# A change to a kernel

A Trainium2 kernel in raw Bass. Each change is traced through the code before it is run; then its result is given, and at the end why.

## The inputs

The reference program's inputs, by name, type and shape:

~~~text
L0_attn_x: float32 [4, 1024, 128]
L0_attn_norm_w: float32 [128]
L0_attn_norm_b: float32 [128]
L0_attn_W_in: float32 [256, 128]
L0_attn_b_in: float32 [256]
L0_attn_A: float32 [256, 16]
L0_attn_B_ssm: float32 [256, 16]
L0_attn_C_ssm: float32 [256, 16]
L0_attn_W_out: float32 [128, 256]
L0_attn_b_out: float32 [128]
L0_ffn_in_proj_w: float32 [384, 128]
L0_ffn_in_proj_b: float32 [384]
L0_ffn_out_proj_w: float32 [128, 128]
L0_ffn_out_proj_b: float32 [128]
L0_ffn_ln1_g: float32 [128]
L0_ffn_ln1_b: float32 [128]
L0_ffn_ln2_g: float32 [128]
L0_ffn_ln2_b: float32 [128]
L0_ffn_w_group: float32 [128, 4]
L0_ffn_b_group: float32 [4]
L0_ffn_w_expert: float32 [4, 128, 2]
L0_ffn_b_expert: float32 [4, 2]
L0_ffn_w1: float32 [8, 128, 256]
L0_ffn_b1: float32 [8, 256]
L0_ffn_w2: float32 [8, 256, 128]
L0_ffn_b2: float32 [8, 128]
L1_attn_W_kv_down: float32 [128, 128]
L1_attn_W_k_up: float32 [128, 128]
L1_attn_W_v_up: float32 [128, 128]
L1_attn_W_q: float32 [128, 128]
L1_attn_W_q_rope: float32 [128, 32]
L1_attn_W_k_rope: float32 [128, 32]
L1_attn_W_o: float32 [128, 128]
L1_ffn_ln1_w: float32 [128]
L1_ffn_ln1_b: float32 [128]
L1_ffn_w_qkv: float32 [128, 384]
L1_ffn_w_proj: float32 [128, 128]
L1_ffn_ln2_w: float32 [128]
L1_ffn_ln2_b: float32 [128]
L1_ffn_gate_w: float32 [128, 8]
L1_ffn_gate_b: float32 [8]
L1_ffn_w1: float32 [8, 128, 512]
L1_ffn_w2: float32 [8, 512, 128]
~~~

## The kernel

This version passes the check below. Parts that the changes do not touch are left out, as marked.

~~~python
from contextlib import ExitStack
import numpy as np
import concourse.bass as bass
from concourse import mybir
F32 = mybir.dt.float32
BF16 = mybir.dt.bfloat16
ACT = mybir.ActivationFunctionType
ALU = mybir.AluOpType
AX = mybir.AxisListType
B, S, D = 4, 1024, 128
NT = 32
TB = 8
H, HD = 16, 8
UNITS = B * H
EPS = 1e-5
NEG = -1.0e30
class Tok:
    def __init__(self, eng):
        self.eng, self.need, self.sem, self.val = eng, False, None, 0
class Queues:
    ENG = ("tensor", "scalar", "vector", "gpsimd", "sync")
    def __init__(self, nc, ctx):
        self.nc, self.ctx = nc, ctx
        self.q = {e: [] for e in self.ENG}
        self.last = {e: None for e in self.ENG}
        self.dma_n = {}
        self.dma_sems = {}
        self.dma_open = []
    def op(self, eng, fn, *waits):
        t = Tok(eng)
        self.q[eng].append((self.flat(waits), fn, t))
        self.last[eng] = t
        return t
    def pe(self, fn, *w):
        return self.op("tensor", fn, *w)
    def act(self, fn, *w):
        return self.op("scalar", fn, *w)
    def dve(self, fn, *w):
        return self.op("vector", fn, *w)
    def pool(self, fn, *w):
        return self.op("gpsimd", fn, *w)
    def flat(self, waits):
        out = []
        for w in waits:
            if isinstance(w, Tok):
                w.need = True
                out.append(w)
            elif w:
                out.extend(self.flat(w))
        return out
    def dma(self, stream, dst, src, *waits, eng="sync"):
        n = self.dma_n.get(stream, 0)
        self.dma_n[stream] = n + 1
        if stream not in self.dma_sems:
            self.dma_sems[stream] = self.ctx.enter_context(self.nc.semaphore("d_" + stream))
        t = Tok("dma")
        t.need, t.sem, t.val = True, self.dma_sems[stream], 16 * (n + 1)
        self.q[eng].append((self.flat(waits), lambda e: e.dma_start(dst, src), t))
        self.dma_open.append(t)
        return t
    def barrier(self, *extra):
        ends = [self.last[e] for e in ("tensor", "scalar", "vector", "gpsimd") if self.last[e] is not None]
        for e in self.ENG:
            self.q[e].append((self.flat([ends, extra]), None, None))
        return ends
    def finish(self, toks):
        self.q["sync"].append((self.flat([toks]), None, None))
    def emit(self, block):
        for e in ("tensor", "scalar", "vector", "gpsimd"):
            sem = self.ctx.enter_context(self.nc.semaphore("s_" + e))
# ... lines 71 to 75 left out
        def program(name):
            def run(eng):
                seen = {}
                for waits, fn, t in self.q[name]:
                    best = {}
                    for w in waits:
                        if w.val > best.get(id(w.sem), (None, 0))[1]:
                            best[id(w.sem)] = (w.sem, w.val)
                    for k, (s, v) in best.items():
                        if seen.get(k, 0) < v:
                            eng.wait_ge(s, v)
                            seen[k] = v
                    if fn is None:
                        continue
                    ins = fn(eng)
                    if t.eng == "dma":
                        ins.then_inc(t.sem, 16)
                    elif t.need:
                        ins.then_inc(t.sem, 1)
            return run
        block.tensor(program("tensor"))
        block.scalar(program("scalar"))
        block.vector(program("vector"))
        block.gpsimd(program("gpsimd"))
        block.sync(program("sync"))
class Bank:
    def __init__(self, t):
        self.t, self.free = t, None
def build(nc, ins, out):
    with ExitStack() as ctx:
        q = Queues(nc, ctx)
        def sb(name, shape, dt=F32):
            return ctx.enter_context(nc.sbuf_tensor(name, shape, dt))
        X = sb("X", [128, NT, 128])
        Z = sb("Z", [128, NT, 128])
        W = sb("W", [128, NT, 128])
        ZT = sb("ZT", [128, NT * 128])
        VP = sb("VP", [128, NT, 168])
        PB = sb("PB", [128, 12, 512])
        NB = 4
        RK = sb("RK", [128, NB, 4, 1024], BF16)
        W1 = sb("W1", [128, 8 * 512])
        W2 = sb("W2", [128, 8 * 4 * 128])
        OS = sb("OS", [128, 2, 512])
        WT = sb("WT", [128, 1920])
        identf = sb("identf", [128, 128])
        identb = sb("identb", [128, 128], BF16)
        maskb = sb("maskb", [128, 384], BF16)
        sel = sb("sel", [128, 18])
        bc = sb("bc", [128, 6, 128])
        cols = sb("cols", [128, 40])
        st = sb("st", [128, NT, 6])
        mv = sb("mv", [128, NT, 2])
        rs = sb("rs", [128, 4, NT])
        small = sb("small", [128, 4, 64])
        nms = sb("nms", [24, 4, 128], BF16)
        gs = sb("gs", [128, 14, NT * 8])
        ctt = OS[0:8, :, :]
        b2s = sb("b2s", [8, 128])
        bank = [Bank(ctx.enter_context(nc.psum_tensor(f"bank{i}", [128, 512], F32))) for i in range(8)]
        QD = nc.dram_tensor("q_parts", (B, 5, 128, 1024), BF16, kind="Internal").ap()
        KD = nc.dram_tensor("k_parts", (B, 5, 128, 1024), BF16, kind="Internal").ap()
        RQD = nc.dram_tensor("rq_parts", (B, 5, 32, 1024), BF16, kind="Internal").ap()
        RKD = nc.dram_tensor("rk_parts", (B, 5, 32, 1024), BF16, kind="Internal").ap()
        def load(stream, dst, src, *w, eng="sync"):
            return q.dma(stream, dst, src, *w, eng=eng)
        xin = ins["x"].rearrange("(t p) d -> p t d", p=128)
        tx = [q.dma("x%d" % b, X[:, 8 * b:8 * b + 8, :], xin[:, 8 * b:8 * b + 8, :]) for b in range(B)]
        t_cols = load("c_cols", cols[:, :], ins["cols"], eng="scalar")
        t_idf = load("c_idf", identf[:, :], ins["identf"], eng="scalar")
        t_idb = load("c_idb", identb[:, :], ins["identb"], eng="scalar")
        t_mask = load("c_mask", maskb[:, :], ins["maskb"], eng="scalar")
        t_sel = load("c_sel", sel[:, :], ins["sel"], eng="scalar")
        t_bc = load("c_bc", bc[:, :, :], ins["rows"].partition_broadcast(128), eng="scalar")
        wssm = WT[:, 0:1280]
        t_ws = load("c_ws", wssm, ins["w_ssm"], eng="scalar")
        def ln_stats(src, b, *w):
            lo, hi = 8 * b, 8 * b + 8
            a = [q.dve(lambda e, t=t: e.bn_stats(st[:, t, :], src[:, t, :]), *w) for t in range(lo, hi)]
            g = [q.dve(lambda e, t=t: e.bn_aggr(mv[:, t, :], st[:, t, :]), a[t - lo]) for t in range(lo, hi)]
            ve, sd, r, n = (rs[:, i, lo:hi] for i in range(4))
            t1 = q.dve(lambda e: e.tensor_scalar(ve, mv[:, lo:hi, 1], EPS, None, ALU.add), g[-1])
            t2 = q.act(lambda e: e.activation(sd, ve, ACT.Sqrt), t1)
            t3 = q.dve(lambda e: e.reciprocal(r, sd), t2)
            t4 = q.dve(lambda e: e.tensor_tensor(n, r, r, ALU.mult), t3)
            t5 = q.dve(lambda e: e.tensor_tensor(n, n, ve, ALU.mult), t4)
            t6 = q.dve(lambda e: e.tensor_scalar(n, n, -0.5, 1.5, ALU.mult, ALU.add), t5)
            return q.dve(lambda e: e.tensor_tensor(r, r, n, ALU.mult), t6)
        def ln_apply(dst, src, b, t_r):
            for t in range(8 * b, 8 * b + 8):
                k = q.dve(lambda e, t=t: e.tensor_scalar(dst[:, t, :], src[:, t, :], mv[:, t, 0:1], rs[:, 2, t:t + 1],
                                                         ALU.subtract, ALU.mult), t_r)
            return k
        def transposed(src, b, t_src, dst, scale=None, bias=None, pair=(6, 7)):
            toks = []
            for c in range(2 * b, 2 * b + 2):
                bk = bank[pair[c % 2]]
                for j in range(4):
                    p = q.pe(lambda e, j=j, c=c, bk=bk: e.transpose(bk.t[:, 128 * j:128 * j + 128], src[:, 4 * c + j, :],
                                                                    identf[:, :]), t_src, bk.free, t_idf)
                o = dst[:, 512 * c:512 * c + 512]
                if scale is None:
                    bk.free = q.act(lambda e, o=o, bk=bk: e.activation(o, bk.t[:, :], ACT.Copy), p)
                else:
# ... lines 180 to 257 left out
        t_vz = q.pool(lambda e: e.memset(VP[:, :, 144:168], 0.0))
        VH = VP[:, :, 0:144].rearrange("p t (h c) -> p t h c", c=9)
        t_vo = q.pool(lambda e: e.memset(VH[:, :, :, 8:9], 1.0))
        def attention(layer, wq, wk, wv, qb, kb, vb, wrope, t_w, t_zt):
# ... lines 262 to 305 left out
            for c in range(8):
# ... lines 307 to 312 left out
                if causal:
                    b0, b1 = bank[4], bank[5]
                    p0 = q.pe(lambda e, c=c: e.matmul(b0.t[0:64, :], wrope[0], ZT[:, 512 * c:512 * c + 512], start=True,
                                                      stop=True), b0.free)
                    p1 = q.pe(lambda e, c=c: e.matmul(b1.t[0:64, :], wrope[1], ZT[:, 512 * c:512 * c + 512], start=True,
                                                      stop=True), b1.free)
                    def rot(x, prev, c=c, p0=p0, p1=p1):
                        o = 512 * (c % 2)
                        m0 = q.dve(lambda e: e.tensor_tensor(x, b0.t[0:64, :], W1[0:64, o:o + 512], ALU.mult), p0, prev, t_w)
                        y = OS2[0:64, :]
                        m1 = q.dve(lambda e: e.tensor_tensor(y, b1.t[0:64, :], W1[0:64, 1024 + o:1536 + o], ALU.mult), p1)
                        b0.free, b1.free = m0, m1
                        return q.dve(lambda e: e.tensor_tensor(x, x, y, ALU.add), m1)
                    parts((b0, p0), 64, None, [(RQD, 0, 32, q_seq), (RKD, 32, 32, k_seq)], c, rot)
                bkk = bank[6 + c % 2]
                for j in range(4):
                    p = q.pe(lambda e, bkk=bkk, c=c, j=j: e.matmul(bkk.t[:, 128 * j:128 * j + 128],
                                                                   ZT[:, 512 * c + 128 * j:512 * c + 128 * j + 128], wv,
                                                                   start=True, stop=True), bkk.free)
                o = VH[:, 4 * c:4 * c + 4, :, 0:8]
                i0 = bkk.t[:, :].rearrange("p (t h c) -> p t h c", t=4, c=8)
                for j in range(4):
                    if vb is None:
                        bkk.free = q.act(lambda e, o=o, i0=i0, j=j: e.activation(o[:, j], i0[:, j], ACT.Copy), p)
                    else:
                        bkk.free = q.dve(lambda e, o=o, i0=i0, j=j: e.tensor_tensor(
                            o[:, j], i0[:, j], vb.rearrange("p (h c) -> p h c", c=8), ALU.add), p, t_bc)
            t_v = bkk.free
            q.barrier(slot_done)
            M0 = 96
            E0 = 104
            t_fill = [q.pool(lambda e, s=s: e.memset(RK[:, s, :, :], 0.0)) for s in range(NB)]
            ones_t = [q.dma("ld%d" % s, RK[M0:M0 + 3, s, 1, :], ins["ones"], t_fill[s]) for s in range(NB)]
            loaded = {}
            mained = {}
            maxed = {}
            def fetch(u):
                s, b, h = u % NB, u // H, u % H
                r = slice(8 * h, 8 * h + 8)
                w = [t_fill[s], ones_t[s], wr[b], mained.get(u - NB)]
                L = []
                def cp(k, row, src):
                    L.append(q.dma("ld%d" % s, RK[row:row + src.shape[0] * src.shape[1], s, k, :], src, w))
                if causal:
                    cp(0, E0, QD[b, 0:3, r, :])
                    cp(1, E0, KD[b, 2:5, r, :])
                    cp(2, E0, QD[b, 2:5, r, :])
                    cp(3, E0, KD[b, 0:3, r, :])
                    if h < NB:
                        cp(0, 0, RQD[b, 0:3])
                        cp(1, 0, RKD[b, 2:5])
                        cp(2, 0, RQD[b, 2:5])
                        cp(3, 0, RKD[b, 0:3])
                else:
                    for i in range(3):
                        cp(0, 24 * i, QD[b, i:i + 3, r, :])
                        cp(1, 24 * i, KD[b, 0:3, r, :])
                if u >= NB:
                    L.append(q.pool(lambda e: e.memset(RK[M0:M0 + 3, s, 0, :], 0.0), mained[u - NB]))
                loaded[u] = L
            if causal:
                mains = [(kt, qh, max(0, 128 * kt - 512 * qh) if kt != 1 else 0) for kt in range(8)
                         for qh in range(kt // 4, 2)]
                maxes = [(qt, kh, min(512, 128 * (qt + 1) - 512 * kh)) for qt in range(8) for kh in range(qt // 4 + 1)]
                t_m2 = q.pool(lambda e: e.memset(small[:, 0:2, 0:16], NEG))
            else:
                mains = [(kt, qh, 0) for kt in range(8) for qh in range(2)]
                maxes = [(qt, kh, 512) for qt in range(8) for kh in range(2)]
                t_m2 = None
            n = len(mains)
            assert len(maxes) == n
            bmain, bmax, bav, bsel = bank[0:3], bank[3:6], bank[6], bank[7]
            btr = bsel
            t_nm = {}
            mcount = [0]
            xcount = [0]
            def max_step(u, i):
                s = u % NB
                qt, kh, wd = maxes[i]
                bkk = bmax[xcount[0] % 3]
                xcount[0] += 1
                diag = causal and kh == qt // 4
                ks = slice(512 * kh, 512 * kh + wd)
                w = loaded[u] if i == 0 else None
                p = q.pe(lambda e: e.matmul(bkk.t[:, 0:wd], RK[:, s, 0, 128 * qt:128 * qt + 128], RK[:, s, 1, ks],
                                            start=True, stop=not diag), bkk.free, w)
                if diag:
                    p = q.pe(lambda e: e.matmul(bkk.t[:, wd - 128:wd], identb[:, :], maskb[:, 0:128], start=False,
                                                stop=True), t_idb, t_mask)
                m2 = small[:, u % 2, 0:16]
                bkk.free = q.dve(lambda e: e.tensor_reduce(m2[:, 2 * qt + kh:2 * qt + kh + 1], bkk.t[:, 0:wd], AX.X,
                                                           ALU.max), p, t_m2)
                if i == n - 1:
                    maxed[u] = bkk.free
            def max_end(u):
                s, k = u % NB, u % 2
                m2 = small[:, k, 0:16]
                nm = small[:, k, 16:24]
                r1 = small[:, k, 24:32]
                pts = small[:, 2 + k, 0:32].bitcast(BF16)
                a = q.dve(lambda e: e.tensor_reduce(nm, m2.rearrange("p (a b) -> p a b", b=2), AX.X, ALU.max, negate=True),
                          maxed[u])
                b_ = q.dve(lambda e: e.tensor_copy(pts[:, 0:8], nm), a)
                c = q.dve(lambda e: e.tensor_tensor(r1, nm, pts[:, 0:8], ALU.subtract), b_)
                d = q.dve(lambda e: e.tensor_copy(pts[:, 8:16], r1), c)
                f = q.dve(lambda e: e.tensor_tensor(pts[:, 16:24], r1, pts[:, 8:16], ALU.subtract), d)
                t_nm[u] = f
            def max_send(u):
                s, k = u % NB, u % 2
                pts = small[:, 2 + k, 0:32].bitcast(BF16)
                tb = btr.t[0:24, 0:64].bitcast(BF16)
                p = q.pe(lambda e: e.transpose(tb, pts[:, 0:24], identb[:, :]), t_nm[u], btr.free, t_idb)
                o = nms[:, u % 4, :]
                btr.free = q.dve(lambda e: e.tensor_copy(o, tb), p, sent.get(u - 4))
                sent[u] = q.dma("nm%d" % (u % 4), RK[M0:M0 + 3, s, 0, :].rearrange("p (t c) -> p t c", t=8), nms[:, u % 4, :],
                                btr.free, loaded[u], maxed[u])
            sent = {}
            t_exp = {}
            t_av = {}
            NPB = 12
            def main_step(u, i):
                s = u % NB
                kt, qh, c0 = mains[i]
                g = u * n + i
                bkk = bmain[g % 3]
                w = sent[u] if i == 0 else None
                qs = slice(512 * qh + c0, 512 * qh + 512)
                diag = causal and (kt // 4 == qh)
                p = q.pe(lambda e: e.matmul(bkk.t[:, c0:512], RK[:, s, 1, 128 * kt:128 * kt + 128], RK[:, s, 0, qs],
                                            start=True, stop=not causal), bkk.free, w)
                if causal:
                    p = q.pe(lambda e: e.matmul(bkk.t[:, c0:512], RK[:, s, 3, 128 * kt:128 * kt + 128],
                                                RK[:, s, 2, qs], start=False, stop=not diag))
                if diag:
                    if kt == 1:
                        p = q.pe(lambda e: e.matmul(bkk.t[:, 0:256], identb[:, :], maskb[:, 128:384], start=False,
                                                    stop=True))
                    else:
                        p = q.pe(lambda e: e.matmul(bkk.t[:, c0:c0 + 128], identb[:, :], maskb[:, 256:384], start=False,
                                                    stop=True))
                if i == n - 1:
                    mained[u] = p
                o = PB[:, g % NPB, c0:512]
                bkk.free = q.act(lambda e: e.activation(o, bkk.t[:, c0:512], ACT.Exp, scale=scale), p,
                                 t_av.get(g - NPB))
                t_exp[g] = bkk.free
            starts = [min(i for i, m in enumerate(mains) if (m[0] % 2, m[1]) == k) for k in ((0, 0), (0, 1), (1, 0), (1, 1))]
            ends = [max(i for i, m in enumerate(mains) if (m[0] % 2, m[1]) == k) for k in ((0, 0), (0, 1), (1, 0), (1, 1))]
            def av_group(gg):
                for g in range(4 * gg, 4 * gg + 4):
                    u, i = g // n, g % n
                    b, h = u // H, u % H
                    kt, qh, c0 = mains[i]
                    j = 2 * (kt % 2) + qh
                    p = q.pe(lambda e, g=g, i=i, b=b, h=h, kt=kt, c0=c0, j=j: e.matmul(
                        bav.t[32 * j:32 * j + 32, c0:512], VP[:, 8 * b + kt, 9 * h:9 * h + 32], PB[:, g % NPB, c0:512],
                        start=(i in starts), stop=(i in ends)), t_exp[g], bav.free, t_v, t_vz, t_vo)
                    t_av[g] = p
                return p
            def out_copy(u, p):
                o = OS[:, u % 2, :]
                bav.free = q.act(lambda e: e.activation(o, bav.t[:, :], ACT.Copy), p, t_os.get(u - 2))
                return bav.free
            t_os = {}
            done_w = {}
            def out_norm(u, t_o):
                b, h = u // H, u % H
                for c in range(4):
                    p = q.pe(lambda e, c=c: e.matmul(bsel.t[:, 18 * c:18 * c + 18], OS[:, u % 2, 128 * c:128 * c + 128],
                                                     sel[:, :], start=True, stop=True), t_o, bsel.free, t_sel)
                t_os[u] = p
                v = bsel.t[:, 0:72].rearrange("p (c f k) -> p c f k", c=4, k=9)
                rc = small[:, u % 2, 32:40].rearrange("p (c f) -> p c f", f=2)
                r = q.dve(lambda e: e.reciprocal(rc, v[:, :, :, 8]), p)
                for f in range(2):
                    wv_ = W[:, 8 * b + 4 * f:8 * b + 4 * f + 4, 8 * h:8 * h + 8]
                    bsel.free = q.dve(lambda e, f=f, wv_=wv_: e.tensor_tensor(
                        wv_, v[:, :, f, 0:8], rc[:, :, f:f + 1].broadcast_to((128, 4, 8)), ALU.mult), r)
                done_w[b] = bsel.free
            LA = 2
            for u in range(3):
                fetch(u)
            pend_o = None
            for u in range(-LA, UNITS + 1):
                for i in range(n):
                    um = u + LA
                    if um < UNITS:
                        max_step(um, i)
                    if 0 <= u < UNITS:
                        main_step(u, i)
                        g = u * n + i
                        if g % 4 == 3 and g >= 7:
                            p = av_group(g // 4 - 1)
                            if (g // 4) % (n // 4) == 0:
                                pend_o = (u - 1, out_copy(u - 1, p))
                    elif u == UNITS and i == 3:
                        p = av_group(UNITS * n // 4 - 1)
                        pend_o = (u - 1, out_copy(u - 1, p))
                    if i == 7 and pend_o is not None:
                        out_norm(*pend_o)
                        pend_o = None
                    if i == 1 and 0 <= um - 1 < UNITS:
                        max_end(um - 1)
                    if i == 4 and 0 <= um - 1 < UNITS:
                        max_send(um - 1)
                nx = u + LA + 1
                if 3 <= nx < UNITS:
                    fetch(nx)
            q.barrier()
            for bkk in bank:
                bkk.free = None
        def project(wo, t_w, resid, dst, bias_row):
            toks = []
            for b in range(B):
                t = transposed(W, b, None, ZT)
                for c in (2 * b, 2 * b + 1):
                    bk = bank[c % 2]
                    for j in range(4):
                        k = 4 * c + j
                        p = q.pe(lambda e, bk=bk, j=j, k=k: e.matmul(bk.t[:, 128 * j:128 * j + 128],
                                                                     ZT[:, 128 * k:128 * k + 128], wo, start=True,
                                                                     stop=True), t, bk.free, t_w)
                    o = dst[:, 4 * c:4 * c + 4, :]
                    r = resid[:, 4 * c:4 * c + 4, :]
                    v = bk.t[:, :].rearrange("p (a b) -> p a b", a=4)
                    bk.free = q.dve(lambda e, o=o, r=r, v=v: e.tensor_tensor(o, r, v, ALU.add), p)
                    last = bk.free
                    if bias_row is not None:
                        last = q.dve(lambda e, o=o: e.tensor_tensor(o, o, bc[:, bias_row:bias_row + 1, :].broadcast_to(
                            (128, 4, 128)), ALU.add), bk.free, t_bc)
                toks.append(last)
            return toks
        def moe(nf, func, t_w, t_c, t_zt, t_ct, has_bias):
            cc = gs[:, 0, :].rearrange("p (t k) -> p t k", k=8)
# ... lines 547 to 608 left out
            return [accs[(c, 3)] for c in range(8)]
        def dv(fn, *w):
            return q.dve(fn, *w)
        gv = [gs[:, i, :] for i in range(14)]
# ... lines 613 to 642 left out
        bk.free = a
        def v3(i, k):
            return gs[:, i, 0:NT * k].rearrange("p (t k) -> p t k", k=k)
        def first_max(lgv, mxi, k, w):
            m = gs[:, mxi + 1, 0:NT]
            a1 = dv(lambda e: e.tensor_reduce(m, lgv, AX.X, ALU.max), w)
            mb = m.unsqueeze(2).broadcast_to((128, NT, k))
            oh = v3(mxi, k)
            a2 = dv(lambda e: e.tensor_tensor(oh, lgv, mb, ALU.is_equal), a1)
            a3 = dv(lambda e: e.tensor_tensor(oh, oh, idx[:, 0:k].unsqueeze(1).broadcast_to((128, NT, k)), ALU.mult), a2, t_idx)
            c = gs[:, mxi + 2, 0:NT]
            a4 = dv(lambda e: e.tensor_reduce(c, oh, AX.X, ALU.max), a3)
            return dv(lambda e: e.tensor_tensor(oh, oh, c.unsqueeze(2).broadcast_to((128, NT, k)), ALU.is_equal), a4), a1
# ... lines 656 to 700 left out
        WF = WT[:, 896:1216]
# ... lines 702 to 743 left out
        bk.free = a
# ... lines 745 to 756 left out
def kernel(**I):
    import numpy as _np
    import ml_dtypes
    import concourse.bacc as _bacc
    from concourse import mybir as _mybir
    from concourse.bass_utils import run_bass_kernel_spmd as _run
    f32 = _np.float32
    I = {k: _np.asarray(v) for k, v in I.items()}
    def chunks(a):
        n = a.shape[0] // 128
        return _np.concatenate([a[128 * c:128 * c + 128] for c in range(n)], axis=1)
    def rep4(a):
        z = _np.zeros((a.shape[0], 16), f32)
        return _np.concatenate([a, z] * 4, axis=1)
    def swap(a):
        return _np.concatenate([a[:, 16:32], a[:, 0:16]], axis=1)
    eye = _np.eye(128, dtype=f32)
    z1 = _np.zeros((128, 1), f32)
    cols = [I["L0_attn_norm_w"][:, None], I["L0_attn_norm_b"][:, None],
            I["L0_attn_b_in"][0:128, None], I["L0_attn_b_in"][128:256, None],
            I["L0_ffn_in_proj_b"][0:128, None], I["L0_ffn_in_proj_b"][128:256, None], z1, z1,
            I["L0_ffn_b1"].reshape(16, 128).T,
            I["L1_ffn_ln1_w"][:, None], I["L1_ffn_ln1_b"][:, None], I["L1_ffn_ln2_w"][:, None], I["L1_ffn_ln2_b"][:, None]]
    cols = _np.concatenate(cols, axis=1)
    cols = _np.concatenate([cols, _np.zeros((128, 40 - cols.shape[1]), f32)], axis=1)
    rows = _np.stack([I["L0_attn_b_out"], I["L0_ffn_in_proj_b"][256:384], I["L0_ffn_out_proj_b"],
                      I["L0_ffn_ln1_g"], I["L0_ffn_ln1_b"], I["L0_ffn_ln2_g"]])
    kk, qq = _np.meshgrid(_np.arange(128), _np.arange(128), indexing="ij")
    m_max = _np.where(qq > kk, NEG, 0.0)
    m_all = _np.full((128, 128), NEG)
    m_main = _np.where(kk > qq, NEG, 0.0)
    mask = _np.concatenate([m_max, m_all, m_main], axis=1).astype(ml_dtypes.bfloat16)
    sel = _np.zeros((128, 18), f32)
    for j in range(4):
        for r in range(9):
            sel[32 * j + r, 9 * (j % 2) + r] = 1.0
    w_ssm = _np.concatenate([chunks(I["L0_attn_W_in"]), chunks(rep4(I["L0_attn_A"])), chunks(rep4(I["L0_attn_B_ssm"])),
                             chunks(rep4(I["L0_attn_C_ssm"])), chunks(I["L0_attn_W_out"].T)], axis=1)
    w_l0 = _np.concatenate([I["L0_ffn_in_proj_w"].T, I["L0_ffn_out_proj_w"].T, I["L0_ffn_w_group"],
                            I["L0_ffn_w_expert"][:, :, 0].T, I["L0_ffn_w_expert"][:, :, 1].T,
                            _np.zeros((128, 116), f32)], axis=1)
    w_l1 = _np.concatenate([I["L1_attn_W_kv_down"].T, I["L1_attn_W_k_up"], I["L1_attn_W_v_up"], I["L1_attn_W_k_rope"],
                            swap(I["L1_attn_W_k_rope"]), I["L1_attn_W_q"], I["L1_attn_W_q_rope"],
                            swap(I["L1_attn_W_q_rope"]), I["L1_attn_W_o"], _np.zeros((128, 128), f32)], axis=1)
    w_l2 = _np.concatenate([I["L1_ffn_w_qkv"], I["L1_ffn_w_proj"], I["L1_ffn_gate_w"]], axis=1)
    inv = (f32(1.0) / _np.power(f32(10000.0), _np.arange(0, 32, 2, dtype=f32) / f32(32))).astype(f32)
    fr = _np.outer(_np.arange(S, dtype=f32), inv).astype(f32).T
    cs, sn = _np.cos(fr), _np.sin(fr)
    rope = _np.concatenate([_np.concatenate([cs, cs, cs, cs]), _np.concatenate([-sn, sn, -sn, sn])], axis=1).astype(f32)
    be = I["L0_ffn_b_expert"]
    arrays = {
        "x": I["L0_attn_x"].reshape(B * S, D), "cols": cols, "rows": rows, "rows2": I["L0_ffn_ln2_b"][None, :],
        "identf": eye, "identb": eye.astype(ml_dtypes.bfloat16), "maskb": mask, "sel": sel,
        "ones": _np.ones((3, 1024), ml_dtypes.bfloat16), "zeros": _np.zeros((3, 1024), ml_dtypes.bfloat16),
        "idx": _np.arange(8, 0, -1).astype(f32),
        "gate_b": _np.concatenate([I["L0_ffn_b_group"], be[:, 0], be[:, 1], I["L1_ffn_gate_b"]]),
        "w_ssm": w_ssm, "w_l0": w_l0, "w_l1": w_l1, "w_l2": w_l2, "rope": rope,
        "L0w1": I["L0_ffn_w1"].transpose(1, 0, 2).reshape(128, 2048),
# ... lines 815 to 818 left out
    }
    nc = _bacc.Bacc("TRN2", target_bir_lowering=False, num_devices=1)
    feed, aps = {}, {}
    for name, a in arrays.items():
        a = _np.ascontiguousarray(a)
        feed[f"in_{name}"] = a
        aps[name] = nc.dram_tensor(f"in_{name}", a.shape, _mybir.dt.from_np(a.dtype), kind="ExternalInput").ap()
    out = nc.dram_tensor("out_0", (B * S, D), F32, kind="ExternalOutput").ap()
    build(nc, aps, out)
    r = _run(nc, [feed], core_ids=[0])
    return r.results[0]["out_0"].reshape(B, S, D)
~~~

## The check

Each version is built for the chip and then run in the instruction-level simulator with its race detector on. The run must end, and the outputs must be finite and agree with the reference within bounds. A version can fail by a data race, a semaphore race, a deadlock, NaN or inf, wrong values, a read of memory that it has not written, or a refusal by the build. The simulator fills memory that was never written with NaN and refuses most reads of bytes that still belong to an earlier tile.

## Change 1, to the kernel above

~~~diff
--- before.py
+++ after.py
@@ -120,8 +120,7 @@
         WT = sb("WT", [128, 1920])
         identf = sb("identf", [128, 128])
         identb = sb("identb", [128, 128], BF16)
-        maskb = sb("maskb", [128, 384], BF16)
-        sel = sb("sel", [128, 18])
+        maskb = sb("maskb", [128, 256], BF16)
         bc = sb("bc", [128, 6, 128])
         cols = sb("cols", [128, 40])
         st = sb("st", [128, NT, 6])
@@ -145,7 +144,6 @@
         t_idf = load("c_idf", identf[:, :], ins["identf"], eng="scalar")
         t_idb = load("c_idb", identb[:, :], ins["identb"], eng="scalar")
         t_mask = load("c_mask", maskb[:, :], ins["maskb"], eng="scalar")
-        t_sel = load("c_sel", sel[:, :], ins["sel"], eng="scalar")
         t_bc = load("c_bc", bc[:, :, :], ins["rows"].partition_broadcast(128), eng="scalar")
         wssm = WT[:, 0:1280]
         t_ws = load("c_ws", wssm, ins["w_ssm"], eng="scalar")
@@ -341,24 +339,35 @@
             q.barrier(slot_done)
             M0 = 96
             E0 = 104
-            t_fill = [q.pool(lambda e, s=s: e.memset(RK[:, s, :, :], 0.0)) for s in range(NB)]
-            ones_t = [q.dma("ld%d" % s, RK[M0:M0 + 3, s, 1, :], ins["ones"], t_fill[s]) for s in range(NB)]
+            NS = 6 if causal else 8
+            def slot(u, k, r0=0, r1=128):
+                s = u % NS
+                if not causal:
+                    return RK[r0:r1, s // 2, 2 * (s % 2) + k, :]
+                if s < 4:
+                    return RK[r0:r1, s, k, :]
+                return W2[r0:r1, 2048 * (s - 4) + 512 * k:2048 * (s - 4) + 512 * k + 512].bitcast(BF16)
+            NK = 4 if causal else 2
+            t_fill, ones_t = [], []
+            for s in range(NS):
+                t_fill.append([q.pool(lambda e, s=s, k=k: e.memset(slot(s, k), 0.0)) for k in range(NK)])
+                ones_t.append(q.dma("ld%d" % s, slot(s, 1, M0, M0 + 3), ins["ones"], t_fill[s]))
             loaded = {}
             mained = {}
             maxed = {}
             def fetch(u):
-                s, b, h = u % NB, u // H, u % H
+                s, b, h = u % NS, u // H, u % H
                 r = slice(8 * h, 8 * h + 8)
-                w = [t_fill[s], ones_t[s], wr[b], mained.get(u - NB)]
+                w = [t_fill[s], ones_t[s], wr[b], mained.get(u - NS)]
                 L = []
                 def cp(k, row, src):
-                    L.append(q.dma("ld%d" % s, RK[row:row + src.shape[0] * src.shape[1], s, k, :], src, w))
+                    L.append(q.dma("ld%d" % s, slot(u, k, row, row + src.shape[0] * src.shape[1]), src, w))
                 if causal:
                     cp(0, E0, QD[b, 0:3, r, :])
                     cp(1, E0, KD[b, 2:5, r, :])
                     cp(2, E0, QD[b, 2:5, r, :])
                     cp(3, E0, KD[b, 0:3, r, :])
-                    if h < NB:
+                    if h < NS:
                         cp(0, 0, RQD[b, 0:3])
                         cp(1, 0, RKD[b, 2:5])
                         cp(2, 0, RQD[b, 2:5])
@@ -367,35 +376,31 @@
                     for i in range(3):
                         cp(0, 24 * i, QD[b, i:i + 3, r, :])
                         cp(1, 24 * i, KD[b, 0:3, r, :])
-                if u >= NB:
-                    L.append(q.pool(lambda e: e.memset(RK[M0:M0 + 3, s, 0, :], 0.0), mained[u - NB]))
+                if u >= NS:
+                    L.append(q.pool(lambda e: e.memset(slot(u, 0, M0, M0 + 3), 0.0), mained[u - NS],
+                                    q.last["gpsimd"]))
                 loaded[u] = L
             if causal:
-                mains = [(kt, qh, max(0, 128 * kt - 512 * qh) if kt != 1 else 0) for kt in range(8)
+                mains = [(kt, hh, qh, max(0, 128 * kt - 512 * qh)) for kt in range(8) for hh in range(2)
                          for qh in range(kt // 4, 2)]
                 maxes = [(qt, kh, min(512, 128 * (qt + 1) - 512 * kh)) for qt in range(8) for kh in range(qt // 4 + 1)]
                 t_m2 = q.pool(lambda e: e.memset(small[:, 0:2, 0:16], NEG))
             else:
-                mains = [(kt, qh, 0) for kt in range(8) for qh in range(2)]
+                mains = [(kt, hh, qh, 0) for kt in range(8) for hh in range(2) for qh in range(2)]
                 maxes = [(qt, kh, 512) for qt in range(8) for kh in range(2)]
                 t_m2 = None
-            n = len(mains)
-            assert len(maxes) == n
+            n, n2 = len(maxes), len(mains)
+            assert n2 == 2 * n
             bmain, bmax, bav, bsel = bank[0:3], bank[3:6], bank[6], bank[7]
-            btr = bsel
-            t_nm = {}
-            mcount = [0]
-            xcount = [0]
+            t_nm, sent, t_exp, t_av, t_os = {}, {}, {}, {}, {}
+            NPB = 12
             def max_step(u, i):
-                s = u % NB
                 qt, kh, wd = maxes[i]
-                bkk = bmax[xcount[0] % 3]
-                xcount[0] += 1
+                bkk = bmax[(u * n + i) % 3]
                 diag = causal and kh == qt // 4
-                ks = slice(512 * kh, 512 * kh + wd)
                 w = loaded[u] if i == 0 else None
-                p = q.pe(lambda e: e.matmul(bkk.t[:, 0:wd], RK[:, s, 0, 128 * qt:128 * qt + 128], RK[:, s, 1, ks],
-                                            start=True, stop=not diag), bkk.free, w)
+                p = q.pe(lambda e: e.matmul(bkk.t[:, 0:wd], slot(u, 0)[:, 128 * qt:128 * qt + 128],
+                                            slot(u, 1)[:, 512 * kh:512 * kh + wd], start=True, stop=not diag), bkk.free, w)
                 if diag:
                     p = q.pe(lambda e: e.matmul(bkk.t[:, wd - 128:wd], identb[:, :], maskb[:, 0:128], start=False,
                                                 stop=True), t_idb, t_mask)
@@ -405,119 +410,105 @@
                 if i == n - 1:
                     maxed[u] = bkk.free
             def max_end(u):
-                s, k = u % NB, u % 2
-                m2 = small[:, k, 0:16]
-                nm = small[:, k, 16:24]
-                r1 = small[:, k, 24:32]
+                k = u % 2
+                m2, nm, r1 = small[:, k, 0:16], small[:, k, 16:24], small[:, k, 24:32]
                 pts = small[:, 2 + k, 0:32].bitcast(BF16)
                 a = q.dve(lambda e: e.tensor_reduce(nm, m2.rearrange("p (a b) -> p a b", b=2), AX.X, ALU.max, negate=True),
                           maxed[u])
-                b_ = q.dve(lambda e: e.tensor_copy(pts[:, 0:8], nm), a)
-                c = q.dve(lambda e: e.tensor_tensor(r1, nm, pts[:, 0:8], ALU.subtract), b_)
-                d = q.dve(lambda e: e.tensor_copy(pts[:, 8:16], r1), c)
-                f = q.dve(lambda e: e.tensor_tensor(pts[:, 16:24], r1, pts[:, 8:16], ALU.subtract), d)
-                t_nm[u] = f
+                b_ = q.pool(lambda e: e.tensor_copy(pts[:, 0:8], nm), a, q.last["gpsimd"])
+                c = q.pool(lambda e: e.tensor_tensor(r1, nm, pts[:, 0:8], ALU.subtract), b_)
+                d = q.pool(lambda e: e.tensor_copy(pts[:, 8:16], r1), c)
+                t_nm[u] = q.pool(lambda e: e.tensor_tensor(pts[:, 16:24], r1, pts[:, 8:16], ALU.subtract), d)
             def max_send(u):
-                s, k = u % NB, u % 2
-                pts = small[:, 2 + k, 0:32].bitcast(BF16)
-                tb = btr.t[0:24, 0:64].bitcast(BF16)
-                p = q.pe(lambda e: e.transpose(tb, pts[:, 0:24], identb[:, :]), t_nm[u], btr.free, t_idb)
+                pts = small[:, 2 + u % 2, 0:32].bitcast(BF16)
+                tb = bsel.t[0:24, 0:64].bitcast(BF16)
+                p = q.pe(lambda e: e.transpose(tb, pts[:, 0:24], identb[:, :]), t_nm[u], bsel.free, t_idb)
                 o = nms[:, u % 4, :]
-                btr.free = q.dve(lambda e: e.tensor_copy(o, tb), p, sent.get(u - 4))
-                sent[u] = q.dma("nm%d" % (u % 4), RK[M0:M0 + 3, s, 0, :].rearrange("p (t c) -> p t c", t=8), nms[:, u % 4, :],
-                                btr.free, loaded[u], maxed[u])
-            sent = {}
-            t_exp = {}
-            t_av = {}
-            NPB = 12
-            def main_step(u, i):
-                s = u % NB
-                kt, qh, c0 = mains[i]
-                g = u * n + i
+                bsel.free = q.act(lambda e: e.activation(o, tb, ACT.Copy), p, sent.get(u - 4))
+                sent[u] = q.dma("nm%d" % (u % 4), slot(u, 0, M0, M0 + 3).rearrange("p (t c) -> p t c", t=8), o,
+                                bsel.free, loaded[u], maxed[u])
+            def main_step(pr, i):
+                kt, hh, qh, c0 = mains[i]
+                u = 2 * pr + hh
+                g = pr * n2 + i
                 bkk = bmain[g % 3]
-                w = sent[u] if i == 0 else None
+                w = sent[u] if kt == 0 else None
                 qs = slice(512 * qh + c0, 512 * qh + 512)
-                diag = causal and (kt // 4 == qh)
-                p = q.pe(lambda e: e.matmul(bkk.t[:, c0:512], RK[:, s, 1, 128 * kt:128 * kt + 128], RK[:, s, 0, qs],
-                                            start=True, stop=not causal), bkk.free, w)
+                ks = slice(128 * kt, 128 * kt + 128)
+                diag = causal and kt // 4 == qh
+                p = q.pe(lambda e: e.matmul(bkk.t[:, c0:512], slot(u, 1)[:, ks], slot(u, 0)[:, qs], start=True,
+                                            stop=not causal), bkk.free, w)
                 if causal:
-                    p = q.pe(lambda e: e.matmul(bkk.t[:, c0:512], RK[:, s, 3, 128 * kt:128 * kt + 128],
-                                                RK[:, s, 2, qs], start=False, stop=not diag))
+                    p = q.pe(lambda e: e.matmul(bkk.t[:, c0:512], slot(u, 3)[:, ks], slot(u, 2)[:, qs], start=False,
+                                                stop=not diag))
                 if diag:
-                    if kt == 1:
-                        p = q.pe(lambda e: e.matmul(bkk.t[:, 0:256], identb[:, :], maskb[:, 128:384], start=False,
-                                                    stop=True))
-                    else:
-                        p = q.pe(lambda e: e.matmul(bkk.t[:, c0:c0 + 128], identb[:, :], maskb[:, 256:384], start=False,
-                                                    stop=True))
-                if i == n - 1:
-                    mained[u] = p
+                    p = q.pe(lambda e: e.matmul(bkk.t[:, c0:c0 + 128], identb[:, :], maskb[:, 128:256], start=False,
+                                                stop=True))
+                mained[u] = p
                 o = PB[:, g % NPB, c0:512]
                 bkk.free = q.act(lambda e: e.activation(o, bkk.t[:, c0:512], ACT.Exp, scale=scale), p,
                                  t_av.get(g - NPB))
                 t_exp[g] = bkk.free
-            starts = [min(i for i, m in enumerate(mains) if (m[0] % 2, m[1]) == k) for k in ((0, 0), (0, 1), (1, 0), (1, 1))]
-            ends = [max(i for i, m in enumerate(mains) if (m[0] % 2, m[1]) == k) for k in ((0, 0), (0, 1), (1, 0), (1, 1))]
             def av_group(gg):
                 for g in range(4 * gg, 4 * gg + 4):
-                    u, i = g // n, g % n
-                    b, h = u // H, u % H
-                    kt, qh, c0 = mains[i]
-                    j = 2 * (kt % 2) + qh
-                    p = q.pe(lambda e, g=g, i=i, b=b, h=h, kt=kt, c0=c0, j=j: e.matmul(
+                    pr, i = g // n2, g % n2
+                    kt, hh, qh, c0 = mains[i]
+                    b, h = pr // 8, 2 * (pr % 8) + hh
+                    j = 2 * hh + qh
+                    p = q.pe(lambda e, g=g, b=b, h=h, kt=kt, c0=c0, j=j, qh=qh: e.matmul(
                         bav.t[32 * j:32 * j + 32, c0:512], VP[:, 8 * b + kt, 9 * h:9 * h + 32], PB[:, g % NPB, c0:512],
-                        start=(i in starts), stop=(i in ends)), t_exp[g], bav.free, t_v, t_vz, t_vo)
+                        start=(kt == 0), stop=(kt == (3 + 4 * qh if causal else 7))), t_exp[g], bav.free, t_v, t_vz, t_vo)
                     t_av[g] = p
-                return p
-            def out_copy(u, p):
-                o = OS[:, u % 2, :]
-                bav.free = q.act(lambda e: e.activation(o, bav.t[:, :], ACT.Copy), p, t_os.get(u - 2))
-                return bav.free
-            t_os = {}
-            done_w = {}
-            def out_norm(u, t_o):
-                b, h = u // H, u % H
+                if (gg + 1) % (n2 // 4) == 0:
+                    pr = (gg + 1) // (n2 // 4) - 1
+                    o = OS[:, pr % 2, :]
+                    bav.free = q.act(lambda e: e.activation(o, bav.t[:, :], ACT.Copy), p, t_os.get(pr - 2))
+                    t_out[pr] = bav.free
+            t_out = {}
+            def out_turn(pr):
                 for c in range(4):
-                    p = q.pe(lambda e, c=c: e.matmul(bsel.t[:, 18 * c:18 * c + 18], OS[:, u % 2, 128 * c:128 * c + 128],
-                                                     sel[:, :], start=True, stop=True), t_o, bsel.free, t_sel)
-                t_os[u] = p
-                v = bsel.t[:, 0:72].rearrange("p (c f k) -> p c f k", c=4, k=9)
-                rc = small[:, u % 2, 32:40].rearrange("p (c f) -> p c f", f=2)
-                r = q.dve(lambda e: e.reciprocal(rc, v[:, :, :, 8]), p)
-                for f in range(2):
-                    wv_ = W[:, 8 * b + 4 * f:8 * b + 4 * f + 4, 8 * h:8 * h + 8]
-                    bsel.free = q.dve(lambda e, f=f, wv_=wv_: e.tensor_tensor(
-                        wv_, v[:, :, f, 0:8], rc[:, :, f:f + 1].broadcast_to((128, 4, 8)), ALU.mult), r)
-                done_w[b] = bsel.free
-            LA = 2
-            for u in range(3):
-                fetch(u)
-            pend_o = None
-            for u in range(-LA, UNITS + 1):
-                for i in range(n):
-                    um = u + LA
-                    if um < UNITS:
-                        max_step(um, i)
-                    if 0 <= u < UNITS:
-                        main_step(u, i)
-                        g = u * n + i
-                        if g % 4 == 3 and g >= 7:
-                            p = av_group(g // 4 - 1)
-                            if (g // 4) % (n // 4) == 0:
-                                pend_o = (u - 1, out_copy(u - 1, p))
-                    elif u == UNITS and i == 3:
-                        p = av_group(UNITS * n // 4 - 1)
-                        pend_o = (u - 1, out_copy(u - 1, p))
-                    if i == 7 and pend_o is not None:
-                        out_norm(*pend_o)
-                        pend_o = None
-                    if i == 1 and 0 <= um - 1 < UNITS:
-                        max_end(um - 1)
-                    if i == 4 and 0 <= um - 1 < UNITS:
-                        max_send(um - 1)
-                nx = u + LA + 1
-                if 3 <= nx < UNITS:
-                    fetch(nx)
+                    p = q.pe(lambda e, c=c: e.transpose(bsel.t[:, 128 * c:128 * c + 128],
+                                                        OS[:, pr % 2, 128 * c:128 * c + 128], identf[:, :]),
+                             t_out[pr], bsel.free, t_idf)
+                t_os[pr] = p
+            def out_scale(pr):
+                v = bsel.t[:, :].rearrange("p (c f k) -> p f c k", c=4, k=32)
+                rc = small[:, pr % 2, 32:48].rearrange("p (c f) -> p f c", f=4)
+                t_rc[pr] = q.dve(lambda e: e.reciprocal(rc, v[:, :, :, 8]), t_os[pr])
+            t_rc = {}
+            def out_write(pr, j):
+                b, h, qh = pr // 8, 2 * (pr % 8) + j // 2, j % 2
+                v = bsel.t[:, :].rearrange("p (c f k) -> p f c k", c=4, k=32)
+                rc = small[:, pr % 2, 32:48].rearrange("p (c f) -> p f c", f=4)
+                o = W[:, 8 * b + 4 * qh:8 * b + 4 * qh + 4, 8 * h:8 * h + 8]
+                bsel.free = q.dve(lambda e: e.tensor_tensor(
+                    o, v[:, j, :, 0:8], rc[:, j, :].unsqueeze(2).broadcast_to((128, 4, 8)), ALU.mult), t_rc[pr])
+            LEAD = n2 + (14 if causal else 12)
+            at = {}
+            def plan(t, fn, *a):
+                at.setdefault(t, []).append((fn, a))
+            for u in range(UNITS):
+                end = n * (u + 1) - 1
+                plan(-1 if u < NS else LEAD + n2 * ((u - NS) // 2 + 1) + u % 2, fetch, u)
+                plan(end + 2, max_end, u)
+                plan(end + (7 if causal else 8), max_send, u)
+            for pr in range(UNITS // 2):
+                done = LEAD + n2 * (pr + 1) - 1 + 4
+                plan(done + 2, out_turn, pr)
+                plan(done + 3, out_scale, pr)
+                for j in range(4):
+                    plan(done + 4 + j, out_write, pr, j)
+            total = n2 * (UNITS // 2)
+            for T in range(-1, LEAD + total + 20):
+                if 0 <= T < total:
+                    max_step(T // n, T % n)
+                g = T - LEAD
+                if 0 <= g < total:
+                    main_step(g // n2, g % n2)
+                if g >= 7 and g % 4 == 3 and g // 4 - 1 < total // 4:
+                    av_group(g // 4 - 1)
+                for fn, a in at.get(T, ()):
+                    fn(*a)
             q.barrier()
             for bkk in bank:
                 bkk.free = None
@@ -783,13 +774,8 @@
                       I["L0_ffn_ln1_g"], I["L0_ffn_ln1_b"], I["L0_ffn_ln2_g"]])
     kk, qq = _np.meshgrid(_np.arange(128), _np.arange(128), indexing="ij")
     m_max = _np.where(qq > kk, NEG, 0.0)
-    m_all = _np.full((128, 128), NEG)
     m_main = _np.where(kk > qq, NEG, 0.0)
-    mask = _np.concatenate([m_max, m_all, m_main], axis=1).astype(ml_dtypes.bfloat16)
-    sel = _np.zeros((128, 18), f32)
-    for j in range(4):
-        for r in range(9):
-            sel[32 * j + r, 9 * (j % 2) + r] = 1.0
+    mask = _np.concatenate([m_max, m_main], axis=1).astype(ml_dtypes.bfloat16)
     w_ssm = _np.concatenate([chunks(I["L0_attn_W_in"]), chunks(rep4(I["L0_attn_A"])), chunks(rep4(I["L0_attn_B_ssm"])),
                              chunks(rep4(I["L0_attn_C_ssm"])), chunks(I["L0_attn_W_out"].T)], axis=1)
     w_l0 = _np.concatenate([I["L0_ffn_in_proj_w"].T, I["L0_ffn_out_proj_w"].T, I["L0_ffn_w_group"],
@@ -806,7 +792,7 @@
     be = I["L0_ffn_b_expert"]
     arrays = {
         "x": I["L0_attn_x"].reshape(B * S, D), "cols": cols, "rows": rows, "rows2": I["L0_ffn_ln2_b"][None, :],
-        "identf": eye, "identb": eye.astype(ml_dtypes.bfloat16), "maskb": mask, "sel": sel,
+        "identf": eye, "identb": eye.astype(ml_dtypes.bfloat16), "maskb": mask,
         "ones": _np.ones((3, 1024), ml_dtypes.bfloat16), "zeros": _np.zeros((3, 1024), ml_dtypes.bfloat16),
         "idx": _np.arange(8, 0, -1).astype(f32),
         "gate_b": _np.concatenate([I["L0_ffn_b_group"], be[:, 0], be[:, 1], I["L1_ffn_gate_b"]]),
~~~

### Trace

1. Hunks in order.
 - `maskb` shrinks from 384 to 256 columns; the `sel` tile and the `c_sel` load go.
 - Slots: `NS = 6 if causal else 8`. `slot(u, k)` maps onto `RK` or, for causal slots 4 and 5, onto `W2` bitcast to BF16. The fill, ones, `fetch` and row-96 memset follow it, with streams `ld0` to `ld7`.
 - `mains` is now per pair of heads, `(kt, hh, qh, c0)`; the kt 1 special case goes.
 - `max_end` moves four operations to gpsimd; `max_send` moves its copy to scalar.
 - `main_step` and `av_group` index by pair; quadrant `j = 2*hh + qh`.
 - `out_copy`/`out_norm` become a copy inside `av_group`, then `out_turn`, `out_scale` and `out_write` on bank 7.
 - The driver becomes a table `at` keyed by T.
 - On the host, `m_all` and `sel` go.

2. Masks. `maskb[:, 0:128]` is still `m_max`. `maskb[:, 128:256]` is now `m_main`, matching `concatenate([m_max, m_main])`. For kt=1, qh=0, c0 = 128 and the mask lands on columns 128:256, the diagonal block; columns 0:128 are never computed or read. For kt=5, qh=1, c0 = 640-512 = 128. Correct. No printed line still names `sel`.

3. Slot addresses. Non-causal s=7 gives `RK[.., 3, 2+k, :]` with k at most 1, inside 4x4 planes. Causal s=5, k=3 ends at 2048+1536+512 = 4096, exactly `W2`'s 8*4*128 columns; 512 fp32 bitcast to 1024 bf16. Every plane is memset before `ones` and the loads, through `t_fill[s]`. The open question is who else touches `W2` during causal attention. Compute users are behind `q.barrier(slot_done)`. The expert-weight load lies in left-out lines of build, so no fault can be read from it; `W1` holding rope in the same phase suggests loads after the attention, but that is not printed.

4. Fetch order. Causal n = 4+8 = 12 and n2 = 16+8 = 24, so the assert holds; non-causal 16 and 32. Causal LEAD = 38. `fetch(6)` runs at T = 38+24 = 62, before `max_step(6, 0)` at T = 72. `fetch(7)` runs at 63, before 84. Non-causal LEAD = 44, `fetch(8)` at 76, before 128. At T = 62, g = 24, so pair 0 (g 0..23) is complete and `mained[0]` is the last matmul of its first head. Loads overwrite slot 0 only after that token; matmuls complete in program order by the Trainium skill's TensorE page, so earlier max reads are covered too. No `loaded[u]` lookup can miss.

5. Rope rows. `h < NS` loads rope for six successive heads of each batch; six successive u cover all six residues, even for u = 16..21 (slots 4,5,0,1,2,3). Heads 6..15 reuse the same batch's rows. Rows 96..98 are reset by gpsimd after `mained[u-NS]`, and that memset is in `loaded[u]`.

6. `ld` semaphore. The cps wait for `ones_t[s]`, so the first 16 comes from that DMA alone. PE waits for the largest value of `loaded[u]`, the sum of everything issued on that stream. No intermediate value is used while later increments are in flight. `nm%d`: scalar waits `sent.get(u - 4)` before refilling `nms`, and the new DMA waits scalar. Closed.

7. `max_end` across engines. Question: does DVE rewrite `nm` for u+2 while gpsimd still reads u's? `a` waits `maxed[u+2]`, which waits matmuls queued after u's transpose; that transpose waited `t_nm[u]`, the last gpsimd operation. Closed. `pts` of u+2 is written after `a`, hence after the transpose of u finished on PE. gpsimd steps chain b_, c, d, last by tokens, and `b_` also waits `q.last["gpsimd"]`, which orders the `r1` reuse. All operands are in SBUF, so the ban on GpSimd touching PSUM is kept. The scalar copy reads PSUM bf16 at offset 0 and writes SBUF.

8. `sent` timing. Causal `max_send(u)` runs at n(u+1)+6. Odd u first reaches `main_step` at LEAD + n(u-1) + 2 = n(u+1)+16. Even u=0: 18 against 38. Non-causal odd u: +7 against +14. The dictionary entry exists. PE then waits `sent[u]` at every kt 0 step, so both heads are guarded.

9. Bank 7 sharing. `bsel.free` is set only by `out_write`, so a `max_send` falling between `out_turn` and the final `out_write` would overwrite columns 0:64 behind a stale token. Causal: done = 38+24(pr+1)+3, `out_turn` at +2; for pr=0, turn 67, scale 68, writes 69..72. `max_send` occurs at 12(u+1)+6 = 66, 78. It misses the window by one step before and six after. Non-causal: done = 44+32+3 = 79, turn 81, writes 83..86; sends at 16(u+1)+7 = 71, 87. It misses too. Both patterns repeat with n2, a multiple of n, so a middle and the last pair are the same. `out_turn` waits the preceding scalar copy; the next send waits the last DVE write, j=3. Closed, with no spare tick between T = 86 and 87, though tokens, not time, do the ordering.

10. Output group. Group gg runs at g = 4gg+7; the last of pair 0 causal is gg=5 at g = 27, T = 65 = done, so `t_out[0]` precedes `out_turn` at 67. The last pair ends at g = total+3, inside `LEAD + total + 20`; the last write is at LEAD+total+10. `start=(kt == 0)` covers all 512 columns in each quadrant, since c0 = 0 there. The PSUM page gives one has_written bit per quadrant and column and says groups in different quadrants of a bank are independent, so four interleaved starts are safe. Causal stop is kt 3 or 7, the last present.

11. Transpose layout. `OS` [32j+k, 128c+q] becomes bank 7 [q, 128c+32j+k]; `v[:, j, c, 0:8]` and index 8 give values and sum. `VP[.., 9h:9h+32]` reaches 167 of 168. Token block 8b+4qh+c matches `W`'s slice. `rc` uses `small` columns 32:48, clear of 24:32 and of the `pts` rows. `OS` reuse waits `t_os.get(pr - 2)`. fp32 transpose into fp32 PSUM is legal; each DVE multiply has one PSUM input.

12. PB and deadlock. `PB` reuse: main g waits `t_av[g-12]`; at g=12 groups 0 and 1 have been queued. Every wait names a token already appended, so queue order plus waits stays acyclic, including sync, where loads precede later `sent` DMAs.

13. No fault follows from the printed lines. The riskiest new access is bank 7 between `out_turn` and `out_write`, closed by the `plan` offsets of step 9 and `bsel.free`. The remaining doubt is `W2`'s unseen weight load. The forecast is a pass.

Verdict before the run: it passes the check (chance of passing: 82 in 100).

### Result

The version passed the check.

## Why change 1 passed

A near version failed with a data race:

~~~text
RaceCondition: Serialization hazard (Pool instruction with Q7 core 0 writing SBUF partitions 96-111 then Pool instruction with Q7 core 6 writing SBUF partitions 96-111): the earlier instruction is Pool instruction #49 and engine Pool is only synchronized with Pool instructions through #47 when the current instruction issues; two Q7 cores both reading, or both writing, the same 16 SBUF partitions at the same time can corrupt data and hang the Pool engine (seen on trn2 hardware). Make the Pool engine wait for the earlier instruction's completion before it issues the current one.
Earlier instruction:
[cut]
~~~

From that version to this one:

~~~diff
--- before.py
+++ after.py
@@ -378,5 +378,6 @@
                         cp(1, 24 * i, KD[b, 0:3, r, :])
                 if u >= NS:
-                    L.append(q.pool(lambda e: e.memset(slot(u, 0, M0, M0 + 3), 0.0), mained[u - NS]))
+                    L.append(q.pool(lambda e: e.memset(slot(u, 0, M0, M0 + 3), 0.0), mained[u - NS],
+                                    q.last["gpsimd"]))
                 loaded[u] = L
             if causal:
@@ -415,5 +416,5 @@
                 a = q.dve(lambda e: e.tensor_reduce(nm, m2.rearrange("p (a b) -> p a b", b=2), AX.X, ALU.max, negate=True),
                           maxed[u])
-                b_ = q.pool(lambda e: e.tensor_copy(pts[:, 0:8], nm), a)
+                b_ = q.pool(lambda e: e.tensor_copy(pts[:, 0:8], nm), a, q.last["gpsimd"])
                 c = q.pool(lambda e: e.tensor_tensor(r1, nm, pts[:, 0:8], ALU.subtract), b_)
                 d = q.pool(lambda e: e.tensor_copy(pts[:, 8:16], r1), c)
@@ -483,5 +484,5 @@
                 bsel.free = q.dve(lambda e: e.tensor_tensor(
                     o, v[:, j, :, 0:8], rc[:, j, :].unsqueeze(2).broadcast_to((128, 4, 8)), ALU.mult), t_rc[pr])
-            LEAD = n2 + 10
+            LEAD = n2 + (14 if causal else 12)
             at = {}
             def plan(t, fn, *a):
@@ -491,5 +492,5 @@
                 plan(-1 if u < NS else LEAD + n2 * ((u - NS) // 2 + 1) + u % 2, fetch, u)
                 plan(end + 2, max_end, u)
-                plan(end + 5, max_send, u)
+                plan(end + (7 if causal else 8), max_send, u)
             for pr in range(UNITS // 2):
                 done = LEAD + n2 * (pr + 1) - 1 + 4
@@ -499,5 +500,5 @@
                     plan(done + 4 + j, out_write, pr, j)
             total = n2 * (UNITS // 2)
-            for T in range(-1, LEAD + total + 14):
+            for T in range(-1, LEAD + total + 20):
                 if 0 <= T < total:
                     max_step(T // n, T % n)
~~~

It could most easily have broken on Pool. In `fetch`, `e.memset(slot(u, 0, M0, M0 + 3), 0.0)` starts at partition 96, so its Q7 core 0 writes partitions 96-111. In `max_end`, `e.tensor_copy(pts[:, 0:8], nm)` starts at partition 0, so its core 6 writes those same partitions. Different bytes do not help. The rule, from the message, is that Pool must wait for the earlier instruction before two cores both read or both write the same 16 partitions. The GPSIMD page agrees that consecutive Pool instructions are no barrier between cores.

The version passes because the memset and `b_` each take `q.last["gpsimd"]`. Python evaluates it before `op` replaces the entry, so it names the preceding Pool instruction. The later three operations chain through `b_`, `c` and `d`.

The near version lacks both waits. Its message, core 0 then core 6 on 96-111, fits a `fetch` memset followed by `b_`, the only two Pool instructions to which the repair adds a wait.

Its bank 7 schedule was also wrong by count (the printed message does not report this): causal `out_turn` at 63, `max_send` at 64, `out_write` at 65 to 68; non-causal `max_send` at 84 is queued before that tick's last `out_write`. The new `LEAD` and send offsets clear both.

On a chip. No chip run of this version is shown, and a pass in the simulator leaves that open.

The trace in hindsight. The forecast was right. One statement is false: step 9 says `bsel.free` is set only by `out_write`, but `max_send` sets it too, to its scalar copy, as the same step later assumes when `out_turn` waits for that copy. What holds is that neither `out_turn` nor `out_scale` sets it, so the conclusion stands. Step 9 decides the bank 7 risk, and its recounted ticks hold: causal sends at 66 and 78 around 67 to 72, non-causal at 71 and 87 around 81 to 86.

The Q7 hazard was not reached. Step 5 names the memset but not its Pool wait. Step 7 quotes `q.last["gpsimd"]` and credits it only with `r1` reuse, which `maxed[u+2]` already orders; its needed work is separating the row-96 memset from the 128-partition copy.

Step 3 rested on left-out lines for the `W2` load; the pass settles that doubt in the simulator only.

To carry over. When work moves onto Pool beside an instruction starting at another partition, count Q7 cores from each operand's start and require a wait or an explicit drain after the earlier Pool instruction wherever two cores both read or both write the same 16 partitions, even if the bytes differ.
